# A change to a kernel

A Trainium2 kernel in raw Bass. Each change is traced through the code before it is run; then its result is given, and at the end why.

## The inputs

From the reference program:

~~~python
kernel_name = 'mk_conv_preact_d2_conv_nchw96_cb91d3'
~~~

The reference program's inputs, by name, type and shape:

~~~text
x: float32 [8, 96, 256, 256]
L0_conv_w_qkv: float32 [288, 96]
L0_conv_w_proj: float32 [96, 96]
L0_conv_gamma: float32 [96]
L0_conv_beta: float32 [96]
L1_conv_base_w: float32 [96, 1, 5, 5]
L1_conv_base_b: float32 [96]
L1_conv_base_scale: float32 [1, 96, 1, 1]
L1_conv_wconv_w: float32 [3, 384, 1, 5, 5]
L1_conv_wscale: float32 [3, 1, 384, 1, 1]
~~~

## The kernel

This version passes the check below. Parts that the changes do not touch are left out, as marked.

~~~python
from contextlib import ExitStack
from dataclasses import dataclass
import concourse.bass as bass
from concourse import mybir
F32 = mybir.dt.float32
F32R = mybir.dt.float32r
ALU = mybir.AluOpType
ACT = mybir.ActivationFunctionType
AX = mybir.AxisListType
B, C, H, W = 8, 96, 256, 256
WS, NH = 16, 8
HD = C // NH
# ... lines 13 to 16 left out
STRIP = ROWS_STRIP * W
PAIRS = W // WS // 2
# ... lines 19 to 22 left out
STAT = 6
GN_EPS, BN_EPS, K_EPS = 1e-5, 1e-5, 1e-6
TAPS = 5
HALF = W // 2
WROWS = 64
HALO = 4
OROWS = 52
WINDOWS = -(-H // OROWS)
PAIRW = -(-WINDOWS // 2)
IMGS = 4
SETS = B // IMGS
ZW = HALF + 4
V1 = 2 * WROWS
V2 = 2 * HALF
NV1 = 4 * (TAPS + 2) * 2
NV2 = 2 * 2 * TAPS
NPAR = 2 + 2 * B
XP = 8
PARTS = 128
FLAT = C * H * W // PARTS
STATS = 12
PIECE = FLAT // STATS
CHUNKS = PIECE // 512
SROWS = WROWS // 2
SPHASES = 128 // SROWS
# ... lines 48 to 56 stand in the diff
    start = OROWS * t - HALO
    lo, hi = max(0, start), min(H, start + WROWS)
    return lo, hi, lo - start
def wt_attention_kernel(nc, x, wqkv_t, wp_t, gamma, beta, base_w, base_b, base_scale, wconv, wscale,
                        ident, gmean, head96, head8, keps, down, up, inside, out):
    y_dram = nc.dram_tensor("y_scratch", [B, C, H, W], F32, kind="Internal").ap()
    vec1 = nc.dram_tensor("vec1", [C, NV1 * V1], F32, kind="Internal").ap()
    vec2 = nc.dram_tensor("vec2", [C, NV2 * V2], F32, kind="Internal").ap()
    vec3 = nc.dram_tensor("vec3", [C, NV2 * V2], F32, kind="Internal").ap()
    par_dram = nc.dram_tensor("params", [C, NPAR], F32, kind="Internal").ap()
# ... lines 67 to 69 left out
    with ExitStack() as ctx:
# ... lines 71 to 81 left out
        same_grp, to_grp, to_chan = (until_params.enter_context(nc.sbuf_tensor(n, shape, F32)) for n, shape in (
# ... lines 83 to 122 left out
        def merge(dve, f, image):
# ... lines 124 to 127 left out
            dve.sem_inc(f.gathered, 1)
            for j in range(3):
                last = v.bn_aggr(f.mv[:, j, :], f.stat[:, j * third:(j + 1) * third])
            link(last)
            v.tensor_reduce(f.sums[:, 0:2], f.mv[:].rearrange("p j t -> p t j"), AX.X, ALU.add).then_inc(f.merged, 1)
# ... lines 133 to 136 left out
        def deviations(dve, f, ps, image):
# ... lines 138 to 145 left out
            v.tensor_reduce(f.dsum[:], f.parts[:].rearrange("p j t -> p t j"), AX.X, ALU.add).then_inc(f.devs, 1)
        def group_vars(pe, f, ps, image):
            pe.wait_ge(f.devs, image + 1)
            nc.tensor.matmul(ps[0:C, 16:24], to_grp[:], f.dsum[:], start=True, stop=True)
            for j in range(3):
                last = nc.tensor.matmul(ps[0:C, 24:32], to_chan[:, j, :], f.parts[:, j, :], start=j == 0, stop=j == 2)
            last.then_inc(f.gvars, 1)
        def spread_vars(dve, f, ps, image):
# ... lines 154 to 156 left out
            v.tensor_scalar(f.tot[:, 0:1], ps[0:C, 17:18], GN_EPS, None, ALU.add).then_inc(f.eps_added, 1)
# ... lines 158 to 173 left out
        with ExitStack() as ph:
# ... lines 175 to 183 left out
            def sem_(name):
                return ph.enter_context(nc.semaphore(name))
            def sb_(name, shape):
                return ph.enter_context(nc.sbuf_tensor(name, shape, F32))
# ... lines 188 to 228 left out
            def _(pool):
# ... lines 230 to 254 left out
                for ia in range(2):
                    for q in range(2):
                        for oa in range(2):
                            for p in range(2):
# ... lines 259 to 265 left out
                                for n, dj in enumerate(djs):
                                    lo = first + 2 * dis[0]
                                    part = p1[:, ia, q, 1 + dj, o, lo:lo + 2 * len(dis) - 1:2]
# ... lines 269 to 282 left out
                pool.sem_inc(padded, 1)
# ... lines 284 to 289 left out
            def _(dve):
# ... lines 291 to 305 left out
                for j in range(3):
                    for r in range(4):
                        part = to_chan[:, j, (3 * r + j) // 4::3]
                        link(v.scalar_tensor_tensor(out=part, in0=ident_sb[:, r::4], scalar=0.25, in1=part,
                                                    op0=ALU.mult, op1=ALU.add))
                dve.sem_inc(grouped, 1)
# ... lines 312 to 319 left out
        stat_y = until_params.enter_context(nc.sbuf_tensor("stat_y", [C, LAST * STAT], F32))
        with ExitStack() as ph:
# ... lines 322 to 325 left out
            CHUNK = STRIP // 4
            xs = ph.enter_context(nc.sbuf_tensor("xs1", [C, XS, STRIP], F32))
# ... lines 328 to 330 left out
            def sem_(name):
                return ph.enter_context(nc.semaphore(name))
            def sb_(name, shape):
                return ph.enter_context(nc.sbuf_tensor(name, shape, F32))
            QR = C + NH
            GW = C + 1
            PART = C + 2 * NH
            ROW = 3 * PART
            wqkv_sb = sb_("wqkv_sb", [C, 3 * C])
            wqkv_hi, wqkv_lo = (ph.enter_context(nc.sbuf_tensor(n, [C, 3 * C], F32R)) for n in ("wqkv_hi", "wqkv_lo"))
# ... lines 341 to 375 left out
            xy_summed, pool_turn = sem_("xy_summed"), sem_("pool_turn")
# ... lines 377 to 403 left out
            def _(sp):
                for dst, src in ((wqkv_sb, wqkv_t), (wp_sb, wp_t), (head96_sb, head96), (head8_sb, head8),
                                 (keps_sb, keps)):
                    sp.dma_start(dst[:], src).then_inc(w_in, 16)
# ... lines 408 to 453 left out
            def _(act):
                s_ = nc.scalar
                def normalise(n, k, c):
                    b = n // STRIPS_IMG
                    part = xs[:, k, c * CHUNK:(c + 1) * CHUNK]
                    s_.activation(part, part, ACT.Identity, scale=xpar[:, bass.ds(b * XP + 3, 1)],
                                  bias=xpar[:, bass.ds(b * XP + 4, 1)]).then_inc(xn_ready, 1)
                def copy_att(u, first):
# ... lines 462 to 464 left out
                    s_.activation(att[:], ps_t[0:C, :], ACT.Copy).then_inc(att_copied, 1)
# ... lines 466 to 476 left out
                def copy_q(u, slot, first):
# ... lines 478 to 480 left out
                    s_.activation(q_sb[:, slot, :], ps_t[0:QR, :], ACT.Copy).then_inc(q_copied, 1)
# ... lines 482 to 516 left out
                s_.activation(wqkv_hi[:], wqkv_sb[:], ACT.Copy).then_inc(w_hi, 1)
# ... lines 518 to 522 left out
            def _(pool):
# ... lines 524 to 526 left out
                def halves(u, n, k, j, first):
# ... lines 528 to 531 left out
                    pool.sem_inc(pool_turn, 1)
# ... lines 533 to 536 left out
                    nc.gpsimd.tensor_tensor(lo, pixels(xs, k, j), hi.bitcast(F32), ALU.subtract).then_inc(xlo_ready, 1)
# ... lines 538 to 545 left out
            def _(pe):
                mm = nc.tensor.matmul
                def project(u, slot, gs):
                    for g in gs:
# ... lines 550 to 554 left out
                        last = mm(o, lo, wqkv_hi[:], start=False, stop=True)
                    return last
                def turn_q(u, slot, first):
# ... lines 558 to 561 left out
                    for g in range(TG):
                        last = nc.tensor.transpose(ps_t[0:QR, g * 128:(g + 1) * 128], tok[:, slot, g, 0:QR], ident_sb[:])
                    last.then_inc(qt_ready, 1)
                def numerators(u, slot, first):
# ... lines 566 to 569 left out
                    for g in range(TG):
                        last = mm(ps_num[:, g, 0:QR], q_sb[:, slot, g * 128:(g + 1) * 128], kv_sb[:, g // 2, :],
                                  start=True, stop=True)
                    last.then_inc(num_ready, 1)
                def kv_sums(u, slot):
                    pe.wait_ge(khat_ready, u + 1)
                    for g in range(TG):
                        w = g // 2
                        last = mm(ps_g[0:QR, w * GW:(w + 1) * GW], tok[:, slot, g, PART:PART + QR],
                                  tok[:, slot, g, 2 * PART:2 * PART + GW], start=g % 2 == 0, stop=g % 2 == 1)
                    last.then_inc(g_ready, 1)
                def project_y(u, first):
# ... lines 582 to 584 left out
                    mm(ps_y, wp_sb[:], att[:], start=True, stop=True).then_inc(y_ready, 1)
                def turn(u):
                    pe.wait_ge(scaled, u + 1)
                    pe.wait_ge(q_copied, u + 1)
                    for g in range(TG):
                        last = nc.tensor.transpose(ps_t[0:C, g * 128:(g + 1) * 128], att_t[:, g, :], ident_sb[:])
                    last.then_inc(turned, 1)
# ... lines 592 to 647 left out
            def _(dve):
                v = nc.vector
                def scale(u, first):
# ... lines 651 to 655 left out
                    v.tensor_tensor(att_t[:].rearrange("p g (h c) -> p g h c", c=HD),
                                    ps_num[:, :, 0:C].rearrange("p g (h c) -> p g h c", c=HD),
                                    rden[:].unsqueeze(3).to_broadcast([128, TG, NH, HD]), ALU.mult).then_inc(scaled, 1)
                def square_sums(u, first):
# ... lines 660 to 662 left out
                    v.tensor_reduce(ss[:].rearrange("p g h -> p (g h)"), sq[:].rearrange("p g (h c) -> p (g h) c", c=HD),
                                    AX.X, ALU.add).then_inc(ss_ready, 1)
# ... lines 665 to 672 left out
                def window_sums(u):
# ... lines 674 to 676 left out
                    v.scalar_tensor_tensor(out=kv_sb[:, :, C:QR], in0=g[:, :, C:C + 1].to_broadcast([QR, 2, NH]),
                                           scalar=keps_sb[:], in1=head8_sb[:].unsqueeze(1).to_broadcast([QR, 2, NH]),
                                           op0=ALU.add, op1=ALU.mult).then_inc(gm_ready, 1)
# ... lines 680 to 689 left out
                def sum_strip(n):
                    dve.wait_ge(xy_counted, (n + 1) * 4)
                    v.tensor_reduce(cxy_strip[:, bass.ds(n, 1)], cxy4[:], AX.X, ALU.add).then_inc(xy_summed, 1)
# ... lines 693 to 741 left out
                v.tensor_tensor(wqkv_lo[:], wqkv_sb[:], wqkv_hi[:].bitcast(F32), ALU.subtract).then_inc(w_split, 1)
# ... lines 743 to 747 left out
        with ExitStack() as ph:
            def sb_(name, shape):
                return ph.enter_context(nc.sbuf_tensor(name, shape, F32))
            def sem_(name):
                return ph.enter_context(nc.semaphore(name))
# ... lines 753 to 780 left out
            def _(dve):
# ... lines 782 to 790 left out
                for b in range(B):
                    last = v.bn_aggr(mv[:, b, :], stat_y[:, b * 128 * STAT:(b + 1) * 128 * STAT])
# ... lines 793 to 802 left out
                dve.sem_inc(veps, 1)
# ... lines 804 to 807 left out
                tt(s1[:, 5:6], gb[:, 1:2], s1[:, 5:6], ALU.subtract)
                link(v.tensor_reduce(cxy[:], cxy_strip[:].rearrange("p (b s) -> p b s", b=B), AX.X, ALU.add))
                tt(mean_n[:], mean_x, gm0, ALU.subtract)
                tt(mean_n[:], mean_n[:], r0, ALU.mult)
                tt(mean_n[:], mean_n[:], mean_y[:], ALU.mult)
                link(v.scalar_tensor_tensor(out=cxy[:], in0=cxy[:], scalar=1.0 / n_img, in1=mean_n[:], op0=ALU.mult,
                                            op1=ALU.subtract))
                link(v.reciprocal(tmp[:], r0))
                tt(cxy[:], cxy[:], tmp[:], ALU.mult)
                link(v.scalar_tensor_tensor(out=m1[:], in0=mean_y[:], scalar=s1[:, 4:5], in1=mean_x, op0=ALU.mult,
                                            op1=ALU.add))
                link(v.tensor_scalar(m1[:], m1[:], s1[:, 5:6], None, ALU.add))
                dve.sem_inc(means, 1)
                link(v.tensor_scalar(tmp[:], var_y[:], s1[:, 4:5], None, ALU.mult))
                link(v.scalar_tensor_tensor(out=tmp[:], in0=cxy[:], scalar=2.0, in1=tmp[:], op0=ALU.mult, op1=ALU.add))
                link(v.scalar_tensor_tensor(out=v1[:], in0=tmp[:], scalar=s1[:, 4:5], in1=var_x, op0=ALU.mult,
                                            op1=ALU.add))
                dve.wait_ge(gmeans, 1)
                tt(tmp[:], m1[:], ps_m[:, 0:B], ALU.subtract)
                link(v.tensor_copy(m1[:], ps_m[:, 0:B]))
                tt(tmp[:], tmp[:], tmp[:], ALU.mult)
                tt(v1[:], v1[:], tmp[:], ALU.add)
                dve.sem_inc(vars_, 1)
                dve.wait_ge(gvars, 1)
                link(v.tensor_scalar(v1[:], ps_v[:, 0:B], GN_EPS, None, ALU.add))
                dve.sem_inc(veps, 1)
                dve.wait_ge(sd, 2)
                link(v.reciprocal(r1[:], tmp[:]))
                link(v.tensor_scalar(tmp[:], m1[:], s1[:, 5:6], -1.0, ALU.subtract, ALU.mult))
                tt(par[:, 2 + B:2 + 2 * B], tmp[:], r1[:], ALU.mult)
                link(v.tensor_copy(par[:, 2:2 + B], r1[:]))
                link(v.tensor_copy(par[:, 0:1], s1[:, 4:5]))
                tt(par[:, 1:2], s1[:, 5:6], gb[:, 2:3], ALU.add)
                dve.sem_inc(par_set, 1)
        until_params.close()
        with ExitStack() as ph:
            def ps_(name, shape):
                return ph.enter_context(nc.psum_tensor(name, shape, F32))
            def sem_(name):
                return ph.enter_context(nc.semaphore(name))
            def sb_(name, shape):
                return ph.enter_context(nc.sbuf_tensor(name, shape, F32))
            def sbr_(name, shape):
                return ph.enter_context(nc.sbuf_tensor(name, shape, F32R))
            LO, HI = 1, 0
            SLOTS = 4
            x1 = [sb_(f"x1_{s}", [128, SPECIAL // 2, IMGS, W]) for s in range(SLOTS)]
            x1_s = sb_("x1_s", [SLOTS * SROWS, IMGS, W])
            xb = sb_("xb", [128, PAIRW, IMGS, W])
            yb = sb_("yb", [128, PAIRW, IMGS, W])
            ob = sb_("ob", [128, PAIRW, IMGS, W])
            zb = [[sbr_(f"zb{g}_{h}", [128, SPECIAL, IMGS, ZW]) for h in range(2)] for g in range(SETS)]
            zs = [[sbr_(f"zs{g}_{h}", [128, IMGS, BLOCKS + 2]) for h in range(2)] for g in range(SETS)]
            raw1 = sb_("raw1", [128, 2 * TAPS, WROWS])
            raw_s = sb_("raw_s", [128, SPHASES * STAPS, SROWS])
            raw2 = sb_("raw2", [128, 2 * TAPS, HALF])
            raw3 = sb_("raw3", [128, 2 * TAPS, HALF])
            mat1 = [[sbr_(f"mat1_{k}_{h}", [128, TAPS, 2 * WROWS]) for h in range(2)] for k in range(2)]
            mat_s = [[sbr_(f"mat_s{k}_{h}", [128, STAPS, 128]) for h in range(2)] for k in range(2)]
            mat2 = [sbr_(f"mat2_{h}", [128, 2, TAPS, HALF]) for h in range(2)]
# ... lines 868 to 881 stand in the diff
            in3_hl = sbr_("in3_hl", [128, 2, 2, IMGS, HALF // 4 + 4])
            in3_p = [in3_hl[:, h] for h in range(2)]
            next_a, next_b = (sbr_(f"next_{h}", [128, IMGS * HALF]) for h in "ab")
            s3 = sb_("s3", [128, 2, 2, IMGS * HALF // 4])
            sum3 = sb_("sum3", [128, 2, IMGS * HALF // 4])
            up3 = sb_("up3", [128, IMGS * HALF // 4, 2])
            low2 = sb_("low2", [128, IMGS * HALF // 2])
            next_ll = sb_("next_ll", [128, IMGS * HALF // 2, 2])
            ps_w = [ps_(f"ps_w{t}", [128, IMGS * HALF]) for t in range(WINDOWS)]
            ps_ll = ps_("ps_ll", [128, IMGS * HALF])
            ps_2 = ps_("ps_2", [128, 2, IMGS * HALF // 2])
            ps_3 = ps_("ps_3", [128, 2, 256])
            prm_in = [sem_(f"prm_in{k}") for k in range(2)]
            pool_turn, sp_turn = sem_("pool_turn_c"), sem_("sp_turn")
            raw_in, mat1_hi, mat1_ready, mat23_hi, mat23_ready = (
# ... lines 897 to 902 stand in the diff
            gain_in = [sem_(f"gain_in{k}") for k in range(2)]
            ll_ready, ll_copied, in2_ready, in3_ready = (sem_(n) for n in ("ll_ready", "ll_copied", "in2_ready", "in3_ready"))
            l3_ready, s3_copied, up3_ready, l2_ready, low2_ready, next_ready = (
                sem_(n) for n in ("l3_ready", "s3_copied", "up3_ready", "l2_ready", "low2_ready", "next_ready"))
            win_ready, s3_summed = sem_("win_ready"), sem_("s3_summed")
            out_ready = sem_("out_ready")
            LEAD = 3 * WINDOWS
            stored = sem_("stored")
            block = ph.enter_context(nc.Block())
            NLOAD = 2 * WINDOWS * 16
            NRAW = (4 + 8 + 2 + 4) * 16
            GROUPS_C = C * SETS
            padded_tiles = ((zb[0][0], 2, ZW), (zb[0][1], 2, ZW), (zb[1][0], 2, ZW), (zb[1][1], 2, ZW),
                            (in2_p[0], 2, HALF // 2 + 4), (in2_p[1], 2, HALF // 2 + 4), (in3_hl, 2, HALF // 4 + 4),
                            (zs[0][0], 1, BLOCKS + 2), (zs[0][1], 1, BLOCKS + 2), (zs[1][0], 1, BLOCKS + 2),
                            (zs[1][1], 1, BLOCKS + 2))
            def zero_pads(eng):
                for t_, n, width in padded_tiles:
# ... lines 921 to 928 stand in the diff
                return slice(slot(k, g) * SROWS, (slot(k, g) + 1) * SROWS)
            def ahead(m, k, g, d):
                n = 2 * k + g + d
                return m + n // 4, n // 2 % 2, n % 2
            @block.sync
            def _(sp):
                def load_prm(c, k):
                    sp.dma_start(prm[k][:], bass.AP(tensor=par_dram.tensor, offset=c * NPAR, ap=[[0, 128], [1, NPAR]])
                                 ).then_inc(prm_in[k], 16)
                def load_gain(c, k):
                    sp.dma_start(gain[k][:], bass.AP(tensor=par_dram.tensor, offset=c * NPAR, ap=[[0, 128], [1, 1]])
                                 ).then_inc(gain_in[k], 16)
                def load_raw(c):
                    for ia in range(2):
                        for q in range(2):
                            first = q * WROWS + ia
                            sp.dma_start(raw1[first:first + WROWS - 1:2, :, :],
                                         bass.AP(tensor=vec1.tensor,
                                                 offset=c * (NV1 * V1) + (((2 * ia + q) * (2 * TAPS + 4) + 2) * V1 + 2),
                                                 ap=[[2, WROWS // 2], [V1, 2 * TAPS], [1, WROWS]])).then_inc(raw_in, 16)
                    for ia in range(2):
                        for q in range(SPHASES):
                            first = q * SROWS + ia
                            sp.dma_start(raw_s[first:first + SROWS - 1:2, :, :],
                                         bass.AP(tensor=vec1.tensor,
                                                 offset=c * (NV1 * V1) + (((2 * ia + q % 2) * (2 * TAPS + 4) + q // 2 * 2) * V1
                                                                          + (2 + WROWS - SROWS)),
                                                 ap=[[2, SROWS // 2], [V1, SPHASES * STAPS], [1, SROWS]])).then_inc(raw_in, 16)
                    for ia in range(2):
                        sp.dma_start(raw2[ia:128:2, :, :],
                                     bass.AP(tensor=vec2.tensor, offset=c * (NV2 * V2) + (ia * 2 * TAPS * V2 + 2),
                                             ap=[[2, HALF // 2], [V2, 2 * TAPS], [1, HALF]])).then_inc(raw_in, 16)
                    for rho in range(4):
                        sp.dma_start(raw3[rho:128:4, :, :],
                                     bass.AP(tensor=vec3.tensor,
                                             offset=c * (NV2 * V2) + (rho // 2 * 2 * TAPS * V2 + 4),
                                             ap=[[4, HALF // 4], [V2, 2 * TAPS], [1, HALF]])).then_inc(raw_in, 16)
                def load(c, g):
                    for t in range(WINDOWS):
                        lo = TILES[t][0]
                        p, pair, n = tile_place(t)
                        for dst, src in ((xb, x), (yb, y_dram)):
                            sp.dma_start(dst[p:p + n, pair],
                                         src[IMGS * g:IMGS * (g + 1), bass.ds(c, 1), lo:lo + n, :].rearrange(
                                             "b o h w -> (o h) b w")).then_inc(xy_in, 16)
                def store(c, g, count):
                    for t in range(WINDOWS):
                        sp.wait_ge(out_ready, count * WINDOWS + (LEAD + t + 1))
                        sp.sem_inc(sp_turn, 1)
                        start, skip, n = TILES[t]
                        p, pair, _ = tile_place(t)
                        p, row = p + skip, start + skip
                        sp.dma_start(out[IMGS * g:IMGS * (g + 1), bass.ds(c, 1), row:row + n, :].rearrange(
                            "b o h w -> (o h) b w"), ob[p:p + n, pair]).then_inc(stored, 16)
                def group(m, k, g, fetch=True, more=True):
                    if fetch:
                        m3, k3, g3 = ahead(m, k, g, 3)
                        sp.wait_ge(x1_ready, m * (4 * PAIRW) + (2 * k + g + 3) * PAIRW)
                        sp.sem_inc(sp_turn, 1)
# ... lines 988 to 992 left out
                sp.sem_inc(stored, 16)
# ... lines 994 to 1001 left out
                sp.wait_ge(mat23_ready, 1)
                load_raw(1)
                with sp.Fori(0, C // 2 - 1) as m:
                    for k in range(2):
# ... lines 1006 to 1008 left out
                        sp.wait_ge(mat23_ready, m * 2 + (k + 2))
# ... lines 1010 to 1013 left out
                sp.wait_ge(stored, 16 * WINDOWS * C * SETS + 16)
            @block.gpsimd
            def _(pool):
                zero_pads(nc.gpsimd)
                def build(turned, hi_done, ready, count):
                    for mat, raw, form in turned:
                        last = nc.gpsimd.tensor_copy(mat[HI][:].rearrange(form), raw)
                    last.then_inc(hi_done, 1)
                    pool.wait_ge(hi_done, count)
                    pool.sem_inc(pool_turn, 1)
                    for mat, raw, form in turned:
                        lo, hi = mat[LO][:].rearrange(form), mat[HI][:].bitcast(F32).rearrange(form)
                        for d in range(0, raw.shape[1], 2):
# ... lines 1027 to 1046 stand in the diff
                        steps(0, k, g, 2 * k + g)
                with eng.Fori(1, C // 2 - 1) as m:
                    for k in range(2):
                        for g in range(SETS):
                            steps(m, k, g, None)
                for k in range(2):
                    for g in range(SETS):
                        steps(C // 2 - 1, k, g, GROUPS_C - 4 + 2 * k + g)
            @block.scalar
            def _(act):
# ... lines 1057 to 1062 stand in the diff
                    for b in range(IMGS):
                        img = IMGS * g + b
                        last = nc.scalar.activation(
                            zn[:, b], x1_s[own(k, g), b], ACT.Identity,
                            scale=prm[k][own(k, g), 2 + img:3 + img], bias=prm[k][own(k, g), 2 + B + img:3 + B + img])
                    last.then_inc(zn_set, 1)
                    for p in range(2):
                        if p == 1 and between is not None:
                            between()
                        ts = slice(p, SPECIAL, 2)
                        pairs = slice(0, SPECIAL // 2)
                        rows = slice(p * WROWS, (p + 1) * WROWS)
                        for q in range(2):
                            for b in range(IMGS):
                                img = IMGS * g + b
                                last = nc.scalar.activation(
                                    z[q * WROWS:(q + 1) * WROWS, ts, b, :],
                                    x1[slot(k, g)][rows, pairs, b, q::2], ACT.Identity,
                                    scale=prm[k][rows, 2 + img:3 + img], bias=prm[k][rows, 2 + B + img:3 + B + img])
# ... lines 1082 to 1088 stand in the diff
                    for t in range(SPECIAL):
                        nc.scalar.activation(zb[g][HI][:, t, :, 2:2 + HALF], z[:, t], ACT.Copy).then_inc(z_hi, 1)
                    nc.scalar.activation(zs[g][HI][:, :, 1:1 + BLOCKS], zq[:], ACT.Copy).then_inc(z_hi, 1)
# ... lines 1092 to 1098 stand in the diff
                    nc.scalar.activation(in3_p[HI][:, :, :, 2:2 + HALF // 4], in3[:], ACT.Copy).then_inc(in3_hi, 1)
                    def copy_s3():
                        act.wait_ge(l3_ready, qn + 1)
                        nc.scalar.activation(s3[:].rearrange("p s h n -> p (s h n)"), ps_3[:].rearrange("p s n -> p (s n)"),
                                             ACT.Copy).then_inc(s3_copied, 1)
                    more = n is None or n + 1 < GROUPS_C
                    m1, k1, g1 = ahead(m, k, g, 1)
                    if more:
                        norm(m1, k1, g1, between=copy_s3)
                    else:
# ... lines 1109 to 1111 left out
                    nc.scalar.activation(next_a[0:64, :], both[0:64], ACT.Copy).then_inc(next_hi, 1)
                    nc.scalar.activation(next_b[64:128, :], both[64:128], ACT.Copy).then_inc(next_hi, 1)
                    if more:
                        leading(qn + 1, g1)
                act.wait_ge(zeroed, N_ZERO)
                norm(0, 0, 0, first=True)
                leading(0, 0)
                loop_groups(act, steps)
            @block.tensor
            def _(pe):
                mm = nc.tensor.matmul
                def split(out_, w, xx, start, stop):
                    mm(out_, w[HI], xx[HI], start=start, stop=False)
                    mm(out_, w[HI], xx[LO], start=False, stop=False)
                    return mm(out_, w[LO], xx[HI], start=False, stop=stop)
                def sum_down(qn, g):
                    for t in range(SPECIAL):
# ... lines 1129 to 1140 stand in the diff
                    def conv(t):
                        pe.wait_ge(out_ready, qn * WINDOWS + (LEAD + t + 1 - WINDOWS))
                        if t == SPECIAL:
                            for d in range(STAPS):
                                split(ps_w[t][:, 0:IMGS * BLOCKS], [mat_s[k][h][:, d, :] for h in range(2)],
                                      [zs[g][h][:, :, d:d + BLOCKS] for h in range(2)], d == 0, False)
                            return
                        for d in range(TAPS):
                            split(ps_w[t][:], [mat1[k][h][:, d, :] for h in range(2)],
                                  [zb[g][h][:, t, :, d:d + HALF] for h in range(2)], d == 0, False)
                    def level(ps, mat, src, width):
                        for s in range(2):
                            for d in range(TAPS):
                                last = split(ps[:, s, 0:IMGS * width], [mat[h][:, s, d, :] for h in range(2)],
                                             [src[h][:, s, :, d:d + width] for h in range(2)], d == 0, d == TAPS - 1)
                        return last
                    pe.wait_ge(mat1_ready, m * 2 + (k + 1))
                    for t in range(2):
                        conv(t)
                    pe.wait_ge(mat23_ready, m * 2 + (k + 1))
                    pe.wait_ge(in3_lo, qn + 1)
                    for s in range(2):
                        for d in range(TAPS):
                            both = (ps_3[:, s, :], mat3[HI][:, s, d, :], in3_hl[:, :, s, :, d:d + HALF // 4])
                            high = (ps_3[:, s, 0:IMGS * HALF // 4], mat3[LO][:, s, d, :],
                                    in3_hl[:, HI, s, :, d:d + HALF // 4])
                            if d == TAPS - 1:
                                mm(*high, start=False, stop=False)
                            last = mm(*both, start=d == 0, stop=d == TAPS - 1)
                            if d < TAPS - 1:
                                mm(*high, start=False, stop=False)
                    last.then_inc(l3_ready, 1)
                    pe.wait_ge(in2_lo, qn + 1)
                    level(ps_2, mat2, in2_p, HALF // 2).then_inc(l2_ready, 1)
                    for t in range(2, WINDOWS):
# ... lines 1176 to 1188 stand in the diff
                pe.wait_ge(down_set, N_SET)
                pe.wait_ge(zeroed, N_ZERO)
                sum_down(0, 0)
                loop_groups(pe, steps)
            @block.vector
            def _(dve):
                v = nc.vector
                def make_x1(m, k, g):
                    qn = m * 4 + (2 * k + g)
                    if g == 0:
                        dve.wait_ge(gain_in[k], m * 16 + 16)
                    dve.wait_ge(xy_in, qn * NLOAD + NLOAD)
                    for i in range(PAIRW):
                        n = 128 if i < SPECIAL // 2 else SROWS
                        to = x1[slot(k, g)][:, i] if i < SPECIAL // 2 else x1_s[own(k, g)]
                        v.scalar_tensor_tensor(out=to.rearrange("p b w -> p (b w)"),
                                               in0=yb[0:n, i].rearrange("p b w -> p (b w)"), scalar=gain[k][0:n],
                                               in1=xb[0:n, i].rearrange("p b w -> p (b w)"), op0=ALU.mult, op1=ALU.add
                                               ).then_inc(x1_ready, 1)
                def trailing(qn, g):
                    for t in range(WINDOWS):
                        dve.wait_ge(z_hi, qn * WINDOWS + t + 1)
                        if t == SPECIAL:
                            inner = [zs[g][h][:, :, 1:1 + BLOCKS] for h in range(2)]
                        else:
                            inner = [zb[g][h][:, t, :, 2:2 + HALF] for h in range(2)]
                        v.tensor_tensor(inner[LO], zq[:] if t == SPECIAL else z[:, t], inner[HI].bitcast(F32), ALU.subtract
                                        ).then_inc(z_lo, 1)
# ... lines 1217 to 1223 stand in the diff
                    last.then_inc(in3_ready, 1)
                def split_in(qn):
                    for hi, lo, full, part, n in ((in3_hi, in3_lo, in3, in3_p, HALF // 4),
                                                  (in2_hi, in2_lo, in2, in2_p, HALF // 2)):
                        dve.wait_ge(hi, qn + 1)
                        v.tensor_tensor(part[LO][:, :, :, 2:2 + n], full[:], part[HI][:, :, :, 2:2 + n].bitcast(F32),
                                        ALU.subtract).then_inc(lo, 1)
                def up_levels(qn):
                    n = IMGS * HALF // 4
                    dve.wait_ge(s3_copied, qn + 1)
                    v.tensor_tensor(sum3[:], s3[:, :, 0], s3[:, :, 1], ALU.add).then_inc(s3_summed, 1)
                    dve.wait_ge(s3_summed, qn + 1)
                    v.tensor_tensor(up3[:, :, 0], sum3[:, 0], sum3[:, 1], ALU.add)
                    v.tensor_tensor(up3[:, :, 1], sum3[:, 0], sum3[:, 1], ALU.subtract).then_inc(up3_ready, 1)
                    dve.wait_ge(l2_ready, qn + 2)
                    dve.wait_ge(up3_ready, qn + 1)
                    v.tensor_tensor(low2[:], up3[:].rearrange("p n c -> p (n c)"), ps_2[:, 0, :], ALU.add
                                    ).then_inc(low2_ready, 1)
                    dve.wait_ge(low2_ready, qn + 1)
                    v.tensor_tensor(next_ll[:, :, 0], low2[:], ps_2[:, 1, :], ALU.add)
                    v.tensor_tensor(next_ll[:, :, 1], low2[:], ps_2[:, 1, :], ALU.subtract).then_inc(next_ready, 1)
                def split_next(qn):
                    both = next_ll[:].rearrange("p n c -> p (n c)")
                    dve.wait_ge(next_hi, qn * 2 + 1)
                    v.tensor_tensor(next_a[64:128, :], both[0:64], next_a[0:64, :].bitcast(F32), ALU.subtract)
                    dve.wait_ge(next_hi, qn * 2 + 2)
                    v.tensor_tensor(next_b[0:64, :], both[64:128], next_b[64:128, :].bitcast(F32), ALU.subtract
                                    ).then_inc(next_lo, 1)
                def finish(qn, mc, k, g, ts):
                    for t in ts:
                        p = (t % 2) * WROWS
                        dve.wait_ge(win_ready, qn * WINDOWS + t + 1)
                        if t == 0:
                            dve.wait_ge(stored, qn * (16 * WINDOWS) + 16)
                            if g == 0:
                                dve.wait_ge(prm_in[k], mc * 16 + 16)
                        for q in range(SPHASES if t == SPECIAL else 0):
                            last = v.scalar_tensor_tensor(
                                out=ob[0:SROWS, t // 2].rearrange("p b w -> p (b w)")[:, q::SPHASES],
                                in0=ps_w[t][q * SROWS:(q + 1) * SROWS, 0:IMGS * BLOCKS], scalar=prm[k][own(k, g), 1:2],
                                in1=x1_s[own(k, g)].rearrange("p b w -> p (b w)")[:, q::SPHASES],
                                op0=ALU.add, op1=ALU.add)
                        for q in range(0 if t == SPECIAL else 2):
                            last = v.scalar_tensor_tensor(
                                out=ob[p:p + WROWS, t // 2].rearrange("p b w -> p (b w)")[:, q::2],
                                in0=ps_w[t][q * WROWS:(q + 1) * WROWS, :], scalar=prm[k][p:p + WROWS, 1:2],
                                in1=x1[slot(k, g)][p:p + WROWS, t // 2].rearrange("p b w -> p (b w)")[:, q::2],
                                op0=ALU.add, op1=ALU.add)
                        last.then_inc(out_ready, 1)
                def steps(m, k, g, n):
                    qn = m * 4 + (2 * k + g)
                    before = n is None or n > 0
# ... lines 1276 to 1283 left out
                        finish(qn - 1, mb, kb, gb_, (3, 4))
                    if n is None or n + 2 < GROUPS_C:
                        make_x1(*ahead(m, k, g, 2))
                    up_levels(qn)
                    split_next(qn)
                    if n is None or n + 1 < GROUPS_C:
                        trailing(qn + 1, ahead(m, k, g, 1)[2])
                v.memset(down_sb[:].bitcast(F32), 0.0).then_inc(down_set, 1)
                v.memset(up_sb[:].bitcast(F32), 0.0).then_inc(down_set, 1)
                v.tensor_reduce(row_pairs[:], ident_sb[:].rearrange("p (a r) -> p a r", r=2), AX.X, ALU.add
# ... lines 1294 to 1311 stand in the diff
                        width = tile_place(t)[2]
                        src = ident_sb[rows:rows + 64, (start + skip) // 2:(start + skip + n) // 2]
                        for q in range(128 // width):
                            which = at[t] + (q // 2 if t == SPECIAL else 0)
                            for to in (0, 64):
                                o = up_sb[to:to + 64, which, q * width + skip:q * width + skip + n]
                                v.tensor_scalar(o.rearrange("p (a r) -> p a r", r=2), src.unsqueeze(2).to_broadcast(
                                    [64, n // 2, 2]), 0.5, None, ALU.mult).then_inc(down_set, 1)
                dve.wait_ge(down_set, N_SET)
                dve.wait_ge(zeroed, N_ZERO)
                dve.sem_inc(out_ready, LEAD)
                dve.sem_inc(l2_ready, 1)
# ... lines 1324 to 1327 left out
                finish(GROUPS_C - 1, C // 2 - 1, 1, 1, range(WINDOWS))
def kernel(**inputs):
# ... lines 1330 to 1335 left out
    same = (heads[:, None] == heads[None, :]).astype(f)
# ... lines 1337 to 1343 left out
    down = np.zeros((128, WINDOWS, HALF), f)
    for t in range(WINDOWS):
        for q in range(2):
            for r in range(HALO, HALO + OROWS):
                row = OROWS * t - HALO + r
                if row < H:
                    down[q * WROWS + r, t, row // 2] = 0.5
    up = np.ascontiguousarray(down.transpose(2, 1, 0))
    inside = np.zeros((128, PAIRW), f)
    for t in range(WINDOWS):
        lo, hi, skip = window_rows(t)
        inside[(t % 2) * WROWS + skip:(t % 2) * WROWS + skip + hi - lo, t // 2] = 1.0
# ... lines 1356 to 1375 left out
~~~

## The check

Each version is built for the chip and then run in the instruction-level simulator with its race detector on. The run must end, and the outputs must be finite and agree with the reference within bounds. A version can fail by a data race, a semaphore race, a deadlock, NaN or inf, wrong values, a read of memory that it has not written, or a refusal by the build. The simulator fills memory that was never written with NaN and refuses most reads of bytes that still belong to an earlier tile.

## Change 1, to the kernel above

~~~diff
--- before.py
+++ after.py
@@ -48,9 +48,9 @@
 STAPS = 3
 BLOCKS = W // SPHASES
 SPECIAL = WINDOWS - 1
-TILES = ((0, 0, WROWS - HALO), (WROWS - 2 * HALO, HALO, WROWS - 2 * HALO),
+TILES = ((0, 0, WROWS - HALO), (WROWS + SROWS - 4 * HALO, HALO, WROWS - 2 * HALO),
          (H - 2 * WROWS + 2 * HALO, HALO, WROWS - 2 * HALO), (H - WROWS, HALO, WROWS - HALO),
-         (2 * WROWS - 4 * HALO, HALO, SROWS - 2 * HALO))
+         (WROWS - 2 * HALO, HALO, SROWS - 2 * HALO))
 def tile_place(t):
     return (t % 2) * WROWS, t // 2, SROWS if t == SPECIAL else WROWS
 def window_rows(t):
@@ -868,14 +868,17 @@
             mat3 = [sbr_(f"mat3_{h}", [128, 2, TAPS, HALF]) for h in range(2)]
             prm = [sb_(f"prm_{k}", [128, NPAR]) for k in range(2)]
             gain = [sb_(f"gain_{k}", [128, 1]) for k in range(2)]
-            down_sb = sbr_("down_sb", [128, SPECIAL + 2, HALF])
-            up_sb = sbr_("up_sb", [128, 8, 128])
+            down_sb = sbr_("down_sb", [128, SPECIAL + 1, HALF])
+            up_sb = sbr_("up_sb", [128, 7, 128])
             row_pairs = sb_("row_pairs", [128, HALF // 2])
-            pair_sums = sb_("pair_sums", [128, 2, WROWS // 2])
+            pair_sums = sb_("pair_sums", [128, WROWS // 2])
             z = sb_("z", [128, SPECIAL, IMGS, HALF])
-            zn = sb_("zn", [SROWS, IMGS, W])
+            rows_and_sums = sb_("rows_and_sums", [2 * SROWS, IMGS * W])
+            zn = rows_and_sums[SROWS:2 * SROWS, :].rearrange("p (b w) -> p b w", b=IMGS)
+            ls = rows_and_sums[0:SROWS, 0:IMGS * HALF]
+            ls_hl = [sbr_(f"ls_{h}", [SROWS, IMGS * HALF]) for h in range(2)]
             zq = sb_("zq", [128, IMGS, BLOCKS])
-            ll1 = sb_("ll1", [128, 2, IMGS, HALF // 2])
+            ll1 = sb_("ll1", [128, IMGS, HALF])
             in2 = sb_("in2", [128, 2, IMGS, HALF // 2])
             in3 = sb_("in3", [128, 2, IMGS, HALF // 4])
             in2_p = [sbr_(f"in2_{h}", [128, 2, IMGS, HALF // 2 + 4]) for h in range(2)]
@@ -897,6 +900,7 @@
                 sem_(n) for n in ("raw_in", "mat1_hi", "mat1_ready", "mat23_hi", "mat23_ready"))
             zeroed = sem_("zeroed")
             xy_in, down_set, zn_set = sem_("xy_in"), sem_("down_set"), sem_("zn_set")
+            ls_set, ls_hi, ls_lo = sem_("ls_set"), sem_("ls_hi"), sem_("ls_lo")
             z_set, z_hi, z_lo, in2_hi, in2_lo, in3_hi, in3_lo, next_hi, next_lo = (
                 sem_(n) for n in ("z_set", "z_hi", "z_lo", "in2_hi", "in2_lo", "in3_hi", "in3_lo", "next_hi", "next_lo"))
             x1_ready = sem_("x1_ready")
@@ -921,8 +925,8 @@
                     for at in (slice(0, n), slice(width - n, width)):
                         eng.memset(t_[:].bitcast(F32)[..., at], 0.0).then_inc(zeroed, 1)
             N_ZERO = 2 * len(padded_tiles)
-            N_SET = 5 + (SPECIAL + 2) + 2 * (2 * 2 * 2 + 2 * SPHASES)
-            UPPER_AT, LOWER_AT = {0: 0, 1: 1, SPECIAL: 2}, {SPECIAL: 4, 2: 6, 3: 7}
+            N_SET = 4 + WINDOWS + 2 * (2 * 5 + SPHASES)
+            UPPER_AT, LOWER_AT = {0: 0, 1: 1, SPECIAL: 2}, {1: 4, 2: 5, 3: 6}
             def slot(k, g):
                 return 2 * k + g
             def own(k, g):
@@ -1027,20 +1031,48 @@
                             at = slice(d, min(d + 2, raw.shape[1]))
                             last = nc.gpsimd.tensor_tensor(lo[:, at], raw[:, at], hi[:, at], ALU.subtract)
                     last.then_inc(ready, 1)
-                with pool.Fori(0, C // 2) as m:
+                def sum_columns(qn, done, count, first=False):
+                    pool.wait_ge(done, count)
+                    pool.wait_ge(zn_set, qn + 1)
+                    if not first:
+                        pool.wait_ge(ll_ready, qn)
+                    pool.sem_inc(pool_turn, 1)
+                    nc.gpsimd.tensor_tensor(ls, rows_and_sums[SROWS:2 * SROWS, 0::2], rows_and_sums[SROWS:2 * SROWS, 1::2], ALU.add).then_inc(ls_set, 1)
+                    pool.wait_ge(ls_set, qn + 1)
+                    pool.sem_inc(pool_turn, 1)
+                    nc.gpsimd.tensor_copy(ls_hl[HI][:], ls).then_inc(ls_hi, 1)
+                    pool.wait_ge(ls_hi, qn + 1)
+                    pool.sem_inc(pool_turn, 1)
+                    nc.gpsimd.tensor_tensor(ls_hl[LO][:], ls, ls_hl[HI][:].bitcast(F32),
+                                            ALU.subtract).then_inc(ls_lo, 1)
+                def build_first(c, k, first=False):
+                    pool.wait_ge(raw_in, c * NRAW + NRAW)
+                    if not first:
+                        pool.wait_ge(out_ready, c * (2 * WINDOWS) + (LEAD - 2 * WINDOWS))
+                    pool.sem_inc(pool_turn, 1)
+                    build([(mat1[k], raw1[:].rearrange("p (d o) m -> p d (o m)", o=2)[:, :, ::-1], "p d m -> p d m"),
+                           (mat_s[k], raw_s[:].rearrange("p (d o) m -> p d (o m)", o=SPHASES)[:, :, ::-1],
+                            "p d m -> p d m")],
+                          mat1_hi, mat1_ready, c + 1)
+                def build_levels(c):
+                    pool.wait_ge(l2_ready, c * 2 + 1)
+                    pool.sem_inc(pool_turn, 1)
+                    build([(mat2, raw2[:, :, ::-1], "p s d m -> p (s d) m"),
+                           (mat3, raw3[:, :, ::-1], "p s d m -> p (s d) m")],
+                          mat23_hi, mat23_ready, c + 1)
+                def channel(c, k):
+                    sum_columns(c * 2 + 1, mat23_ready, c + 1)
+                    build_first(c + 1, 1 - k)
+                    sum_columns(c * 2 + 2, mat1_ready, c + 2)
+                    build_levels(c + 1)
+                sum_columns(0, zeroed, N_ZERO, True)
+                build_first(0, 0, True)
+                build_levels(0)
+                with pool.Fori(0, C // 2 - 1) as m:
                     for k in range(2):
-                        pool.wait_ge(raw_in, m * (2 * NRAW) + (k + 1) * NRAW)
-                        pool.wait_ge(out_ready, m * (4 * WINDOWS) + (2 * k - 2) * WINDOWS + LEAD)
-                        pool.sem_inc(pool_turn, 1)
-                        build([(mat1[k], raw1[:].rearrange("p (d o) m -> p d (o m)", o=2)[:, :, ::-1], "p d m -> p d m"),
-                               (mat_s[k], raw_s[:].rearrange("p (d o) m -> p d (o m)", o=SPHASES)[:, :, ::-1],
-                                "p d m -> p d m")],
-                              mat1_hi, mat1_ready, m * 2 + (k + 1))
-                        pool.wait_ge(l2_ready, m * 4 + (2 * k + 1))
-                        pool.sem_inc(pool_turn, 1)
-                        build([(mat2, raw2[:, :, ::-1], "p s d m -> p (s d) m"),
-                               (mat3, raw3[:, :, ::-1], "p s d m -> p (s d) m")],
-                              mat23_hi, mat23_ready, m * 2 + (k + 1))
+                        channel(m * 2 + k, k)
+                channel(C - 2, 0)
+                sum_columns(C * 2 - 1, mat23_ready, C)
             def loop_groups(eng, steps):
                 for k in range(2):
                     for g in range(SETS):
@@ -1057,6 +1089,7 @@
                 def norm(m, k, g, first=False, between=None):
                     if not first:
                         act.wait_ge(z_lo, (m * 4 + (2 * k + g)) * WINDOWS)
+                        act.wait_ge(ls_set, m * 4 + (2 * k + g))
                     if g == 0:
                         act.wait_ge(prm_in[k], m * 16 + 16)
                     act.wait_ge(x1_ready, m * (4 * PAIRW) + (2 * k + g + 1) * PAIRW)
@@ -1082,7 +1115,7 @@
                     act.wait_ge(zn_set, m * 4 + (2 * k + g + 1))
                     for q in range(SPHASES):
                         last = nc.scalar.activation(zq[q * SROWS:(q + 1) * SROWS].rearrange("p b j -> p (b j)"),
-                                                    zn[:].rearrange("p b w -> p (b w)")[:, q::SPHASES], ACT.Copy)
+                                                    rows_and_sums[SROWS:2 * SROWS, q::SPHASES], ACT.Copy)
                     last.then_inc(z_set, 1)
                 def leading(qn, g):
                     act.wait_ge(z_set, qn + 1)
@@ -1092,7 +1125,7 @@
                 def steps(m, k, g, n):
                     qn = m * 4 + (2 * k + g)
                     act.wait_ge(ll_ready, qn + 1)
-                    nc.scalar.activation(ll1[:].rearrange("p v b j -> p (v b j)"), ps_ll[:], ACT.Copy).then_inc(ll_copied, 1)
+                    nc.scalar.activation(ll1[:].rearrange("p b w -> p (b w)"), ps_ll[:], ACT.Copy).then_inc(ll_copied, 1)
                     act.wait_ge(in2_ready, qn * 2 + 2)
                     nc.scalar.activation(in2_p[HI][:, :, :, 2:2 + HALF // 2], in2[:], ACT.Copy).then_inc(in2_hi, 1)
                     act.wait_ge(in3_ready, qn + 1)
@@ -1129,12 +1162,10 @@
                         pe.wait_ge(z_lo, qn * WINDOWS + (t + 1))
                         for h in (HI, LO):
                             mm(ps_ll[:], down_sb[:, t, :],
-                               zb[g][h][:, t, :, 2:2 + HALF].rearrange("p b (j v) -> p v b j", v=2), start=t + h == 0, stop=False)
-                    pe.wait_ge(z_lo, qn * WINDOWS + WINDOWS)
-                    for v in range(2):
-                        for h in (HI, LO):
-                            last = mm(ps_ll[:, v * HALF * 2:(v + 1) * HALF * 2], down_sb[:, SPECIAL + v, :], zs[g][h][:, :, 1:1 + BLOCKS], start=False,
-                                      stop=v + h == 2)
+                               zb[g][h][:, t, :, 2:2 + HALF], start=t + h == 0, stop=False)
+                    pe.wait_ge(ls_lo, qn + 1)
+                    for h in (HI, LO):
+                        last = mm(ps_ll[:], down_sb[0:SROWS, SPECIAL, :], ls_hl[h][:], start=False, stop=h == LO)
                     last.then_inc(ll_ready, 1)
                 def steps(m, k, g, n):
                     qn = m * 4 + (2 * k + g)
@@ -1176,13 +1207,14 @@
                         conv(t)
                     pe.wait_ge(next_lo, qn + 1)
                     for t in range(WINDOWS):
-                        for at, half in ((UPPER_AT, next_a), (LOWER_AT, next_b)):
-                            if t == SPECIAL:
-                                for v in range(2):
-                                    last = mm(ps_w[t][:, 0:IMGS * BLOCKS], up_sb[:, at[t] + v, :], half[:, v::2], start=False,
-                                              stop=half is next_b and v == 1)
-                            elif t in at:
-                                last = mm(ps_w[t][:], up_sb[:, at[t], :], half[:], start=False, stop=True)
+                        if t == SPECIAL:
+                            for v in range(2):
+                                last = mm(ps_w[t][:, 0:IMGS * BLOCKS], up_sb[:, UPPER_AT[t] + v, :], next_a[:, v::2],
+                                          start=False, stop=v == 1)
+                        elif t in UPPER_AT:
+                            last = mm(ps_w[t][:], up_sb[:, UPPER_AT[t], :], next_a[:], start=False, stop=t not in LOWER_AT)
+                        if t in LOWER_AT:
+                            last = mm(ps_w[t][:], up_sb[:, LOWER_AT[t], :], next_b[:], start=False, stop=True)
                         last.then_inc(win_ready, 1)
                     if n is None or n + 1 < GROUPS_C:
                         sum_down(qn + 1, ahead(m, k, g, 1)[2])
@@ -1217,7 +1249,7 @@
                 def make_in(qn):
                     dve.wait_ge(ll_copied, qn + 1)
                     for s, op in enumerate((ALU.add, ALU.subtract)):
-                        v.tensor_tensor(in2[:, s], ll1[:, 0], ll1[:, 1], op).then_inc(in2_ready, 1)
+                        v.tensor_tensor(in2[:, s], ll1[:, :, 0::2], ll1[:, :, 1::2], op).then_inc(in2_ready, 1)
                     dve.wait_ge(in2_ready, qn * 2 + 2)
                     for s, op in enumerate((ALU.add, ALU.subtract)):
                         last = v.tensor_tensor(in3[:, s], in2[:, 0, :, 0::2], in2[:, 0, :, 1::2], op)
@@ -1294,18 +1326,14 @@
                                 ).then_inc(down_set, 1)
                 dve.wait_ge(down_set, 3)
                 half = WROWS // 2
-                v.tensor_tensor(pair_sums[:, 0], row_pairs[:, 0:half], row_pairs[:, half:2 * half], ALU.add
+                v.tensor_tensor(pair_sums[:], row_pairs[:, 0:half], row_pairs[:, half:2 * half], ALU.add
                                 ).then_inc(down_set, 1)
-                phases = row_pairs[:].rearrange("p (v e a) -> p v e a", v=2, e=2)
-                v.tensor_tensor(pair_sums[:, 1].rearrange("p (v a) -> p v a", v=2), phases[:, :, 0], phases[:, :, 1], ALU.add
-                                ).then_inc(down_set, 1)
-                dve.wait_ge(down_set, 5)
+                dve.wait_ge(down_set, 4)
                 for t, (start, skip, n) in enumerate(TILES):
                     to = slice((start + skip) // 2, (start + skip + n) // 2)
-                    for v_ in range(2 if t == SPECIAL else 1):
-                        first = skip // 2 + v_ * (SROWS // 2)
-                        v.tensor_scalar(down_sb[:, t + v_, to], pair_sums[:, t // SPECIAL, first:first + n // 2], 0.5, None,
-                                        ALU.mult).then_inc(down_set, 1)
+                    at = slice(skip // 2, (skip + n) // 2)
+                    part, src = (SROWS, row_pairs) if t == SPECIAL else (128, pair_sums)
+                    v.tensor_scalar(down_sb[0:part, t, to], src[0:part, at], 0.5, None, ALU.mult).then_inc(down_set, 1)
                 for rows, at in ((0, UPPER_AT), (64, LOWER_AT)):
                     for t in at:
                         start, skip, n = TILES[t]
~~~

### Trace

1. The diff, hunk by hunk.
- `TILES`: tile 1 now starts at row 80, tile 4 (`SPECIAL`) at row 56.
- Buffers: `down_sb` 5 slices, `up_sb` 7, `pair_sums` 2-D; `zn` becomes partitions 32:64 and `ls` partitions 0:32, columns 0:512, of `rows_and_sums` [64, 1024]; new `ls_hl` pair in F32R; `ll1` reshaped.
- New semaphores `ls_set`, `ls_hi`, `ls_lo`.
- `N_SET`, `UPPER_AT`, `LOWER_AT` changed.
- Pool: new `sum_columns`; builds re-pipelined through `channel`.
- `norm` waits on `ls_set`; `zq` reads `rows_and_sums`.
- `ll1` copy: new view.
- `sum_down`: full-width matmuls into `ps_ll`, special part from `ls_hl`.
- Up matmuls into `ps_w[t]` regrouped.
- `make_in` reads even and odd columns.
- `down_sb` setup.

2. Row coverage. Owned rows are start+skip to start+skip+n: tile 0 0..60, tile 4 60..84, tile 1 84..140, tile 2 140..196, tile 3 196..256. No gap, no overlap. Loads are 64 rows from 0, 80, 136, 192 and 32 rows from 56, all inside 256. In low rows (halved): 0..30, 30..42, 42..70, 70..98, 98..128. Tile 1 straddles low row 64, which is why it stands in both `UPPER_AT` and `LOWER_AT`; tile 4 is upper only.

3. `up_sb` for tile 1. Upper: `ident_sb[0:64, 42:70]`, zero for columns 64 and above. Lower: `ident_sb[64:128, 42:70]`, nonzero only for 64..70. The two matmuls on `next_a` and `next_b` add to the full range. Slices used: 0, 1, 2, 3 (special, `q // 2`), 4, 5, 6, which fits 7. Flags: t=0 stops on `next_a`; t=1 has `stop=False`, then stops on `next_b`; t=2 and t=3 skip the `elif` and stop on `next_b`; t=4 stops at v=1. `last` is assigned for each t.

4. `N_SET`. Increments of `down_set`: two memsets, one reduce, one `pair_sums` (4), five `down_sb` writes, then tiles 0, 1, 1, 2, 3 with 2 q × 2 `to` = 20, and special with 4 × 2 = 8. Total 37. Formula: 4 + 5 + 2·(10 + 4) = 37. The counts agree. For t=4, `down_sb[0:32, 4, 30:42]` takes `row_pairs[0:32, 2:14]`: partition r in 4..28 maps to pair r//2, 12 columns each side.

5. Values of the special sum. `ls[r, b·128 + j]` is `zn[r, b, 2j] + zn[r, b, 2j+1]`, since 256 is even and the flat stride 2 stays within each image. With weight 0.5 on row pairs this is the same low band as the other tiles give through phases q=0,1. The output [128, 512] has order (b, j), matching `ll1` [128, IMGS, HALF], and `ll1[:, :, 0::2]`, `ll1[:, :, 1::2]` are the old v=0,1 halves. `start=t + h == 0` holds only for t=0, HI=0; 512 fp32 fill one bank.

6. Operand legality. In the first Pool instruction both inputs start at partition 32 and the output at 0. The Trainium skill, "VectorE: DVE Perf Modes", says the back end refuses `tensor_tensor` when the start partitions of its SBUF inputs differ; here they are equal, and in the subtract both start at 0. Can GpSimd write a different partition range than it reads? The skill page "GPSIMD Engine Reference" assigns each core its own 16 partitions for ordinary compute, yet states no refusal for a shifted output; the Trainium skill does not say. This stays an open risk of a build refusal. All Pool operands are SBUF. ScalarE now writes `zn` at 32:64 from `x1_s[own(k, g)]` starting at 0, 32, 64, 96, all quadrant starts. The matmul has both operands F32R on partitions 0:32.

7. Writers before readers. `zn` is written by `norm` over all four images, 1024 columns, before `zn_set`. `ls` is written in columns 0:512 and read only there. `ls_hl` HI and LO are written whole; no pad is needed. `down_sb` is zeroed by the memset.

8. Hazards on the new buffers, group qn.
- `zn` write → Pool read: `pool.wait_ge(zn_set, qn + 1)`.
- Pool read → next `zn` write: `act.wait_ge(ls_set, qn)` in `norm` of group qn.
- `zq` copies of group qn−1 read `zn`: `act.wait_ge(z_lo, qn * WINDOWS)` follows `z_hi`, which follows `act.wait_ge(z_set, ...)`.
- `ls` write → copy → subtract: waits on `ls_set`, `ls_hi`.
- Does the add of qn overwrite `ls` while the subtract of qn−1 still reads it, or the copy overwrite `ls_hl` under PE? `pool.wait_ge(ll_ready, qn)` is met only by the last matmul of `sum_down(qn−1)`, which came after `pe.wait_ge(ls_lo, qn)`. The skill page "TensorE: Matmul & The Clock Gate" states matmuls finish in program order, so both `ls_hl` reads are done.

9. Removed wait `pe.wait_ge(z_lo, qn * WINDOWS + WINDOWS)`. It also covered the read of `zs[g]` by `conv(SPECIAL)` in `steps(qn)`. Does anything still order `zs[g][LO]`? Before `conv(4)` PE waits `in3_lo >= qn + 1`, which VectorE raises in `split_in(qn)`, issued after `trailing(qn)` at the end of `steps(qn−1)`. That covers the last subtract too if the engine completes in order. `in2_lo` is waited too but is also VectorE; for qn ≥ 1 ScalarE's `act.wait_ge(z_lo, (qn+1) * WINDOWS)` in `norm(qn+1)` covers all five parts, yet comes after `in3_hi`, and reaches PE only through `s3_copied`, `next_lo`, after `conv(4)`. So the order rests on the VectorE stream: several instructions with increments (`in2_ready`, `in3_ready`) lie between, each completing after the `zs` subtract if the engine completes in order. Lines 1276–1283 are left out. A race report here is possible, not certain.

10. Pool counts. `sum_columns` runs for 0, then 2c+1 and 2c+2 for c = 0..94, then 191: all 192 groups in order. Builds run for c = 0..95, `mat1[c % 2]` (c+1 gets `1 - k`). `out_ready` threshold: old 20m + 10k − 10 + 15, new 10c + 5, equal. `l2_ready` old 4m + 2k + 1, new 2c + 1, equal. `raw_in` is (c+1)·NRAW in both. Skipping the wait for c=0 is harmless: first use of `mat1[0]`.

11. Deadlock. Start: `norm(0)` needs no Pool result; `sum_columns(0)`, `build_first(0)`, `build_levels(0)` (needs `l2_ready >= 1`, preset). `sum_columns(1)` needs `zn_set >= 2`; `norm(1)` raises it before `copy_s3`, needing `in3_ready`, `z_lo >= 5`, `ls_set >= 1`, all available. `build_first(c+1)` needs `raw_in` for c+1, loaded after `mat23_ready >= c+1`, and `out_ready >= 10c + 15`, finish of group 2c−1. `sum_columns(2c+2)` needs `ll_ready >= 2c+2` from `sum_down(2c+1)`, needing `ls_lo >= 2c+2`, already issued, and `norm(2c+2)`, inside ScalarE step 2c+1. `build_levels(c+1)` needs `l2_ready >= 2c+3` from PE step 2c+1, which uses mats of c. Last: `sum_columns(191)` waits `mat23_ready >= 96`, reached. No cycle appears in the printed lines.

12. Weighing. Geometry, counts and waits agree, and no fault is certain. Two risks remain: the partition-shifted GpSimd add (refusal) and the `zs` read that lost its direct wait (race), now held by the later `in3_lo` and `in2_lo` waits on the same producing engine. The riskiest new access, `ls_hl` rewritten against PE, is closed by `pool.wait_ge(ll_ready, qn)`. A pass is the likelier outcome.

Verdict before the run: it passes the check (chance of passing: 62 in 100).

### Result

The version passed the check. It also gave the right result on a Trainium2 chip.

## Why change 1 passed

A near version failed with a data race:

~~~text
RaceCondition: Serialization hazard (Pool instruction with Q7 core 2 reading SBUF partitions 32-47 then Pool instruction with Q7 core 0 reading SBUF partitions 32-47): the earlier instruction is Pool instruction #2214 and engine Pool is only synchronized with Pool instructions through #2204 when the current instruction issues; two Q7 cores both reading, or both writing, the same 16 SBUF partitions at the same time can corrupt data and hang the Pool engine (seen on trn2 hardware). Make the Pool engine wait for the earlier instruction's completion before it issues the current one.
Earlier instruction:
[cut]
~~~

From that version to this one:

~~~diff
--- before.py
+++ after.py
@@ -1032,5 +1032,6 @@
                             last = nc.gpsimd.tensor_tensor(lo[:, at], raw[:, at], hi[:, at], ALU.subtract)
                     last.then_inc(ready, 1)
-                def sum_columns(qn, first=False):
+                def sum_columns(qn, done, count, first=False):
+                    pool.wait_ge(done, count)
                     pool.wait_ge(zn_set, qn + 1)
                     if not first:
@@ -1061,9 +1062,9 @@
                           mat23_hi, mat23_ready, c + 1)
                 def channel(c, k):
-                    sum_columns(c * 2 + 1)
+                    sum_columns(c * 2 + 1, mat23_ready, c + 1)
                     build_first(c + 1, 1 - k)
-                    sum_columns(c * 2 + 2)
+                    sum_columns(c * 2 + 2, mat1_ready, c + 2)
                     build_levels(c + 1)
-                sum_columns(0, True)
+                sum_columns(0, zeroed, N_ZERO, True)
                 build_first(0, 0, True)
                 build_levels(0)
@@ -1072,5 +1073,5 @@
                         channel(m * 2 + k, k)
                 channel(C - 2, 0)
-                sum_columns(C * 2 - 1)
+                sum_columns(C * 2 - 1, mat23_ready, C)
             def loop_groups(eng, steps):
                 for k in range(2):
~~~

The most fragile place is the first instruction of `sum_columns`: a GpSimd add that reads `rows_and_sums[SROWS:2 * SROWS, ...]`, partitions 32 to 63. Q7 cores are counted from the operand's start partition, so core 0 reads partitions 32-47. The subtracts in `build` read operands that start at partition 0, where core 2 reads 32-47.

The deciding rule comes from the message: two Q7 cores must not both read, or both write, the same 16 partitions at once. The Trainium skill, "GPSIMD Engine Reference", adds that consecutive Pool instructions are no barrier between cores.

`pool.wait_ge(done, count)` closes this. It waits for the Pool work just issued: `mat23_ready >= c + 1` after `build_levels(c)`, `mat1_ready >= c + 2` after `build_first(c + 1, ...)`, `zeroed >= 22` after `zero_pads`, and `mat23_ready >= 96` before group 191.

The near version lacked that wait. For group 1, `zn_set >= 2` and `ll_ready >= 1` do not depend on `mat23_ready` in the printed lines. The message names #2214 as the earlier instruction, with Pool synchronised only through #2204; the pair is likely a subtract of `build_levels(0)` and the add of `sum_columns(1, ...)`. In the other direction, `pool.wait_ge(ls_set, qn + 1)` holds every later Pool instruction until the add has completed.

The trace in hindsight. The trace missed the deciding line: no step set the add against the preceding `build` subtracts, and step 12 named `ls_hl` as the riskiest access. Steps 4, 8 and 10 carried the forecast; 37, 10c + 5 and 192 groups recount correctly.

Step 9, "reaches PE only through `s3_copied`, `next_lo`", is false: it also arrives by `zn_set` and `ls_lo` at `sum_down(qn + 1)`, likewise after `conv(4)`. Step 11, "`norm(0)` needs no Pool result", is false: `act.wait_ge(zeroed, N_ZERO)`, 22 Pool memsets, precedes it.

Steps 9 and 11 rested on left-out lines for `split_in` and the `load_raw` order. The build accepted the shifted output, and the simulator reported no race on `zs`.

To carry over. When a new GpSimd compute instruction has an operand that starts at a partition other than 0, count its Q7 cores from that start and compare them with the Pool instructions before and after it. Where different cores read, or write, the same 16 partitions, look for a wait on the earlier instruction's completion semaphore with the right count at every call.
